# A change to a kernel

A Trainium2 kernel in raw Bass. Each change is traced through the code before it is run; then its result is given, and at the end why.

## The inputs

The reference program's inputs, by name, type and shape:

~~~text
L0_attn_x: float32 [16, 512, 256]
L0_attn_Wq: float32 [256, 256]
L0_attn_bq: float32 [256]
L0_attn_Wk: float32 [256, 256]
L0_attn_bk: float32 [256]
L0_attn_Wv: float32 [256, 256]
L0_attn_bv: float32 [256]
L0_attn_gamma: float32 [256]
L0_attn_beta: float32 [256]
L0_ffn_router_w: float32 [8, 256]
L0_ffn_experts_bias: float32 [8]
L0_ffn_w1: float32 [8, 256, 512]
L0_ffn_w3: float32 [8, 256, 512]
L0_ffn_w2: float32 [8, 512, 256]
L0_ffn_sw1: float32 [1, 256, 512]
L0_ffn_sw3: float32 [1, 256, 512]
L0_ffn_sw2: float32 [1, 512, 256]
~~~

## The kernel

This version passes the check below. Parts that the changes do not touch are left out, as marked.

~~~python
from contextlib import ExitStack
import concourse.bass as bass
from concourse import mybir
ALU = mybir.AluOpType
ACT = mybir.ActivationFunctionType
AX_X = mybir.AxisListType.X
F32 = mybir.dt.float32
R32 = mybir.dt.float32r
BF16 = mybir.dt.bfloat16
U32 = mybir.dt.uint32
I32 = mybir.dt.int32
P = 128
HIGH_BITS = 0xFFFFF000
MASKED = -float(2**32)
LN1_EPS, LN2_EPS = 1e-5, 1e-8
PART_PAIRS = [(0, 0), (1, 0), (0, 1), (1, 1), (0, 2), (2, 0)]
def await_(engine, sem, count):
    if not isinstance(count, int) or count > 0:
        engine.wait_ge(sem, count)
def chain(engine, sem, per_batch):
    at = [0, 0]
    def begin(batch):
        at[:] = [batch, 0]
    def mark(ins):
        at[1] += 1
        ins.then_inc(sem, 1)
    def link(ins):
        mark(ins)
        engine.wait_ge(sem, at[0] * per_batch + at[1])
    def end():
        assert at[1] == per_batch, tuple(at)
    return begin, mark, link, end
def attention_phase(nc, t, part_dram, xn_dram, rows_dram, top, place):
    B, S, C = t["x"].shape
    H = 16
    D = C // H
    NT = S // P
    NC = C // P
    HT = H // NC
    E = t["rw"].shape[0]
    NPAIR = len(PART_PAIRS)
    ROW_MASK = NPAIR * D
    ROWS_S = ROW_MASK + 1
    ROWS_ST = ROWS_S + 2
    GROUPS, GH = H // 4, 4
    HH = H // 2
    part_scr = nc.dram_tensor("part_scr", (2, 3, NC, P, S), BF16, kind="Internal").ap()
    mask_scr = nc.dram_tensor("mask_scr", (2, S), BF16, kind="Internal").ap()
    neg_scr = nc.dram_tensor("neg_scr", (2, 2 * HH, S), BF16, kind="Internal").ap()
    with ExitStack() as ctx:
        def sb(name, shape, dt=F32):
            return ctx.enter_context(nc.sbuf_tensor(name, shape, dt))
        def ps(name, shape, dt=F32):
            return ctx.enter_context(nc.psum_tensor(name, shape, dt))
        def sem(name):
            return ctx.enter_context(nc.semaphore(name))
# ... lines 57 to 114 left out
        AUG_DMAS = 2 * NPAIR + 2
# ... lines 116 to 126 left out
        NU = len(s_units)
# ... lines 128 to 133 left out
        NPV = GROUPS * NT
        K_BANK, V_BANK, O_BANK = (1, 0, 0, 1), (0, 1, 1, 0), (0, 0, 1, 0)
        K_AT = (9, 11, 15, 17)
        S0, V1, R0, Q1, T1, D1, R1, SH, SL, REM, T2, T3, ROOT, RD, NRD, DH, DL, SUM, MEAN = (
            2, 1, 0, 3, 4, 5, 6, 7, 8, 9, 10, 11, 12, 13, 14, 15, 16, 17, 18)
        TILE_ORDER = [t_ + NC * w for t_ in range(NC) for w in range(2)]
        def unit_view(bank, heads, width):
            return bank[:, 0:heads * width].rearrange("p (h k) -> p h k", h=heads)
        def iterations(engine, body):
            def static(i):
                body(i, i % 2, 1 <= i <= B, 0 <= i < B, 0 <= i + 1 < B, 0 <= i + 2 < B, 0 <= i + 3 < B)
            for i in range(-3, 2):
                static(i)
            with engine.Fori(1, B // 2 - 2) as pair:
                for par in range(2):
                    body(pair * 2 + par, par, True, True, True, True, True)
            for i in range(B - 4, B + 1):
                static(i)
        block = ctx.enter_context(nc.Block())
        @block.sync
        def _(sp):
# ... lines 155 to 157 left out
            sp.dma_start(wst[:, 2], t["wv"].rearrange("(c p) n -> p c n", p=P)).then_inc(w_in, 16)
            def load_x(b):
                sp.dma_start(x_sb[:], t["x"][b].rearrange("(t p) c -> p t c", p=P)).then_inc(x_in, 16)
            load_x(0)
            for dst, src in ((gamma_b, t["gamma"]), (beta_b, t["beta"]), (bv_b, t["bv"]), (rbias_b, t["rb"])):
                sp.dma_start(dst[:], src.rearrange("(a n) -> a n", a=1).to_broadcast([P, src.shape[0]])
                             ).then_inc(rows_in, 16)
            sp.dma_start(rw_sb[:], t["rw"]).then_inc(rows_in, 16)
            sp.dma_start(brow[:, 0:C], t["bq"].rearrange("(a n) -> a n", a=1)).then_inc(rows_in, 16)
            sp.dma_start(brow[:, C:2 * C], t["bk"].rearrange("(a n) -> a n", a=1)).then_inc(rows_in, 16)
            def store_norm(b):
                await_(sp, xn_ready, b + 1)
                sp.dma_start(xn_dram[b].rearrange("(t p) c -> p t c", p=P), xn[:]).then_inc(xn_stored, 16)
                for k in range(2):
                    sp.dma_start(rows_dram[b, k].rearrange("(p r) c -> p (r c)", p=P), zeros[:]).then_inc(cleared, 16)
            def store_parts(b, tt):
                if tt == 0:
                    for k in range(2):
                        await_(sp, aug_loaded[k], 16 * AUG_DMAS * b)
                for w in range(2):
                    await_(sp, b2_done, 2 * NC * b + 2 * tt + w + 1)
                    sp.dma_start(part_scr[w, :, tt].rearrange("a r n -> r a n"),
                                 parts[:, :, tt + NC * w, :]).then_inc(qk_written[tt], 16)
            def store_masks(b):
                await_(sp, mk_out, b + 1)
                sp.dma_start(mask_scr.rearrange("w (t p) -> (w t) p", p=P), mkT[:]).then_inc(mk_stored, 16)
            def load_aug(b, par, tt):
                heads = slice(HH * tt, HH * (tt + 1))
                for n, (qp, kp) in enumerate(PART_PAIRS):
                    for w, part, dst in ((0, qp, q_aug[par]), (1, kp, k_aug[par])):
                        sp.dma_start(dst[n * D:(n + 1) * D, heads].rearrange("d h n -> d (h n)"),
                                     part_scr[w, part, tt].rearrange("(d h) n -> d (h n)", h=HT)
                                     ).then_inc(aug_loaded[tt], 16)
                await_(sp, mk_stored, 16 * (b + 1))
                for w, dst in ((0, q_aug[par]), (1, k_aug[par])):
                    sp.dma_start(dst[ROW_MASK:ROW_MASK + 1, heads], mask_scr[w:w + 1].rearrange(
                        "p (o n) -> p o n", o=1).to_broadcast([1, HH, S])).then_inc(aug_loaded[tt], 16)
            def load_neg(b, par, tt):
                await_(sp, neg_out[tt], b + 1)
                sp.dma_start(neg_scr[tt], negT[:, tt]).then_inc(neg_stored[tt], 16)
                await_(sp, neg_stored[tt], 16 * (b + 1))
                sp.dma_start(q_aug[par][ROWS_S:ROWS_ST, HH * tt:HH * (tt + 1)].rearrange("a h n -> a (h n)"),
                             neg_scr[tt].rearrange("(a h) n -> a (h n)", a=2)).then_inc(neg_loaded[tt], 16)
            await_(sp, pads, 1)
            def body(i, par, tail, attend, maxima, project, norm):
# ... lines 203 to 220 left out
                if attend:
                    await_(sp, a2_ready, i)
                    await_(sp, xn_stored, 16 * (i + 1))
                    sp.dma_start(osum[:], xn_dram[i].rearrange("(t p) c -> p t c", p=P)).then_inc(res_in, 16)
                    sp.dma_start(res[:], t["x"][i].rearrange("(t p) c -> p t c", p=P)).then_inc(res_in, 16)
                if project:
# ... lines 227 to 236 left out
        @block.gpsimd
        def _(pool):
            gp = nc.gpsimd
            gp.memset(identf[:], 1.0).then_inc(consts, 1)
            gp.memset(cmaskf[:], 0.0).then_inc(consts, 1)
            gp.memset(half[:], 0.5).then_inc(consts, 1)
            gp.memset(one[:], 1.0).then_inc(consts, 1)
            await_(pool, consts, 4)
            gp.affine_select(out=identf[:], in_=identf[:], compare_op=ALU.is_equal, fill=0.0, base=0,
                             pattern=[[-1, P]], channel_multiplier=1).then_inc(consts, 1)
# ... lines 247 to 250 left out
            def second(b, k):
                u = TILE_ORDER[k]
                await_(pool, qf_ready, 2 * NC * b + k + 1)
                gp.tensor_tensor(r1[:, u], qf[:, u], parts[:, 0, u], ALU.subtract).then_inc(r1_done, 1)
            def third(b, k):
                u = TILE_ORDER[k]
                await_(pool, b1_done, 2 * NC * b + k + 1)
                gp.tensor_tensor(parts[:, 2, u], r1[:, u], parts[:, 1, u], ALU.subtract).then_inc(b2_done, 1)
            quot_begin, _, quot, quot_end = chain(pool, chain_quot, 5)
            def quotient(b):
# ... lines 261 to 264 left out
                product = r1[:, 0:2].rearrange("p a (t c) -> p (a t) c", c=C)
                await_(pool, q_ready, b + 1)
                await_(pool, b1_done, 2 * NC * b)
                quot(gp.tensor_tensor(ln_t[:], ln_q[:], high_root, ALU.mult))
                quot(gp.tensor_tensor(ln_t[:], ln_t[:], ln_a[:], ALU.subtract))
# ... lines 270 to 272 left out
                quot_end()
                await_(pool, xn_stored, 16 * b)
                await_(pool, xt_ps, NC * b)
                gp.tensor_tensor(xn[:], ln_q[:], product, ALU.add).then_inc(normed, 1)
            await_(pool, rows_in, 16 * 7)
            def body(i, par, tail, attend, maxima, project, norm):
                if tail:
                    await_(pool, res_in, 32 * i)
                    for q in range(NT):
                        gp.tensor_tensor(res[:, q], res[:, q], beta_b[:], ALU.add).then_inc(res_ready, 1)
                    await_(pool, o_normed, GROUPS * i)
                    gp.tensor_tensor(osum[:], osum[:], y[:], ALU.add).then_inc(osum_ready, 1)
                if project:
# ... lines 286 to 288 left out
                if tail:
                    await_(pool, v2_ready, i)
                    gp.tensor_tensor(sm2[:, 3], sm2[:, 2], half[:], ALU.pow).then_inc(s2_ready, 1)
                if project:
                    third(i + 2, 1)
                if norm:
                    await_(pool, v1_ready, i + 4)
                    gp.tensor_tensor(sm[:, 2], sm[:, 1], half[:], ALU.pow).then_inc(s1_ready, 1)
                if project:
                    second(i + 2, 2)
                if tail:
                    await_(pool, y_scaled, i)
                    await_(pool, res_ready, NT * i)
                    gp.tensor_tensor(y[:], y[:], res[:], ALU.add).then_inc(y_done, 1)
                if project:
# ... lines 304 to 309 left out
        @block.scalar
        def _(act):
            fn = nc.scalar.activation
            def exps(b, u):
                g, j, h, heads = st_units[u]
                w = S - P * j
                await_(act, st_scored, NU * b + u + 1)
                if u == first_unit[g, j]:
                    await_(act, pv_done, NPV * b + NT * g + j - 1)
                fn(pT[:, j % 2, h:h + heads, 0:w], unit_view(st_ps[u % 2], heads, w), ACT.Exp).then_inc(exp_done, 1)
            def copy_out(b, g):
                await_(act, pv_done, NPV * b + NT * (g + 1))
                await_(act, o_ps, GROUPS * b + g - 1)
                fn(oTs[:, g % 2], oT[g % 2][:], ACT.Copy).then_inc(ot_copied, 1)
            def copy_neg(b, tt):
                await_(act, neg_ps[tt], b + 1)
                await_(act, neg_stored[tt], 16 * b)
                fn(negT[:, tt], misc[1][0:2 * HH, 0:S // 2].bitcast(BF16), ACT.Copy).then_inc(neg_out[tt], 1)
            def x_high(b, c):
                await_(act, xt_ps, NC * b + c + 1)
                fn(xhl[:, 0, c], misc[1 - c][:], ACT.Copy).then_inc(xh_done, 1)
            def tile_out(b, k):
                u = TILE_ORDER[k]
                await_(act, qk_ps, 2 * NC * b + k + 1)
                if k == 0:
                    await_(act, b2_done, 2 * NC * b)
                await_(act, qk_written[k // 2], 32 * b)
                scale = float(D) ** -0.5 if u < NC else 1.0
                fn(parts[:, 0, u], misc[K_BANK[k]][:], ACT.Relu, bias=bcol[:, u:u + 1], scale=scale)
                fn(qf[:, u], misc[K_BANK[k]][:], ACT.Relu, bias=bcol[:, u:u + 1], scale=scale).then_inc(qf_ready, 1)
            await_(act, bcol_ok, 1)
            def body(i, par, tail, attend, maxima, project, norm):
                for s in range(NU):
# ... lines 343 to 348 left out
                    if s == 4 and maxima:
                        await_(act, v_out, NT * (i + 2))
                        await_(act, pv_done, NPV * i)
                        fn(v_aug[1 - par][:, :, :, 0:D], vtmp[:].rearrange("p t (h d) -> p t h d", h=H),
                           ACT.Relu).then_inc(vaug_done, 1)
# ... lines 354 to 357 left out
                    if s == 12 and tail:
                        await_(act, a2_ready, i)
                        for q in range(NT):
                            last = fn(junk[:, q], y[:, q], ACT.Square, accum_out=vs[:, q:q + 1])
# ... lines 362 to 364 left out
                    if s == 13 and project:
                        await_(act, mk_ps, i + 3)
                        await_(act, mk_stored, 16 * (i + 2))
                        fn(mkT[:], misc[1][0:2 * NT, 0:P // 2].bitcast(BF16), ACT.Copy).then_inc(mk_out, 1)
                    if s == 24 and attend:
# ... lines 370 to 372 left out
                    if s == 8 and norm:
                        await_(act, a_ready, i + 4)
                        fn(ln_t[:], ln_a[:], ACT.Square).then_inc(sq_done, 1)
                    if s == 35 and attend:
# ... lines 377 to 379 left out
        def _(dve):
# ... lines 381 to 402 left out
            setup(vec.tensor_tensor(wv[1][:, :, 0:C], wst[:, 2], wv[0][:, :, 0:C].bitcast(F32), ALU.subtract))
            await_(dve, rows_in, 16 * 7)
            for a in range(2):
                vec.tensor_copy(browp[:, C * a:C * (a + 1)].rearrange("o (t d h) -> o t d h", t=NC, h=HT),
# ... lines 407 to 419 left out
            def fold(src16, final, do):
                v = src16.rearrange("p t (a b) -> p t a b", b=4)
                t1 = tree1[:].rearrange("p t (a b) -> p t a b", b=4)
                do(vec.tensor_tensor(t1[:, :, 0], v[:, :, 0], v[:, :, 1], ALU.add))
                do(vec.tensor_tensor(t1[:, :, 1], v[:, :, 2], v[:, :, 3], ALU.add))
                fold4(t1[:, :, 0], t1[:, :, 1], final, do)
            def fold4(a, b, final, do):
                do(vec.tensor_tensor(tree2[:], a, b, ALU.add))
                t2 = tree2[:].rearrange("p t (a b) -> p t a b", b=2)
                do(vec.tensor_tensor(tree3[:], t2[:, :, :, 0], t2[:, :, :, 1], ALU.add))
                do(vec.tensor_tensor(final, tree3[:, :, 0], tree3[:, :, 1], ALU.add))
            def ln_mean(b):
                ln_begin(b)
                await_(dve, x_in, 16 * (b + 1))
                ln(vec.tensor_reduce(lanes[:], x_sb[:].rearrange("p t (k l) -> p t l k", l=16), AX_X, ALU.add))
            def ln_mean_fold(b):
                fold(lanes[:], sm[:, SUM], ln)
            def ln_centre(b):
                ln(vec.tensor_scalar(sm[:, MEAN], sm[:, SUM], 1.0 / C, None, ALU.mult))
                for i in range(NT):
                    last = vec.tensor_scalar(ln_a[:, i], x_sb[:, i], sm[:, MEAN, i:i + 1], None, ALU.subtract)
                last.then_inc(a_ready, 1)
            def ln_var(b):
                await_(dve, sq_done, b + 1)
                ln(vec.tensor_reduce(lanes[:, :, 0:8], ln_t[:].rearrange("p t (w k) -> p t w k", k=C // 8), AX_X,
                                     ALU.add))
            def ln_var_fold(b):
                fold4(lanes[:, :, 0:4], lanes[:, :, 4:8], sm[:, SUM], ln)
                vec.tensor_scalar(sm[:, V1], sm[:, SUM], 1.0 / C, LN1_EPS, ALU.mult, ALU.add).then_inc(v1_ready, 1)
            s = [sm[:, k] for k in range(20)]
            def ln_root(b):
                await_(dve, s1_ready, b + 1)
                ln(vec.reciprocal(s[R0], s[S0]))
                ln(vec.tensor_tensor(s[Q1], s[V1], s[R0], ALU.mult))
                ln(vec.tensor_tensor(s[T1], s[Q1], s[S0], ALU.add))
                ln(vec.tensor_scalar(s[D1], s[T1], 0.5, None, ALU.mult))
                ln_mark(vec.reciprocal(s[R1], s[D1]))
                ln(vec.tensor_scalar(s[SH].bitcast(U32), s[D1].bitcast(U32), HIGH_BITS, None, ALU.bitwise_and))
# ... lines 458 to 471 left out
            def ln_quotient(b):
                for i in range(NT):
                    last = vec.tensor_scalar(ln_q[:, i], ln_a[:, i], sm[:, RD, i:i + 1], None, ALU.mult)
                ln(last)
            def ln_quotient_bits(b):
                vec.tensor_scalar(ln_q[:].bitcast(U32), ln_q[:].bitcast(U32), HIGH_BITS, None, ALU.bitwise_and
                                  ).then_inc(q_ready, 1)
            def ln_masks(b):
                await_(dve, normed, b + 1)
                ln(vec.tensor_reduce(lanes[:], xn[:].rearrange("p t (k l) -> p t l k", l=16), AX_X, ALU.add))
            def ln_masks_end(b):
                fold(lanes[:], sm[:, SUM], ln)
                ln(vec.tensor_scalar(msk[:], sm[:, SUM], 0.0, None, ALU.not_equal))
                await_(dve, mk_ps, b)
                ln_mark(vec.tensor_scalar(mq[:, b], msk[:], 1.0, None, ALU.mult))
                ln_mark(vec.tensor_scalar(mk[:, 0], msk[:], 1.0, None, ALU.mult))
                vec.tensor_scalar(mk[:, 1], msk[:], 1.0, -MASKED, ALU.subtract, ALU.mult).then_inc(xn_ready, 1)
            def x_low(b, c):
                await_(dve, xh_done, NC * b + c + 1)
                vec.tensor_tensor(xhl[:, 1, c], misc[1 - c][:], xhl[:, 0, c].bitcast(F32), ALU.subtract
                                  ).then_inc(xl_done, 1)
            def second_part(b, k):
                await_(dve, r1_done, 2 * NC * b + k + 1)
                u = TILE_ORDER[k]
                vec.tensor_copy(parts[:, 1, u], r1[:, u]).then_inc(b1_done, 1)
            def values_out(b, q):
                await_(dve, v_ps, NT * b + q + 1)
                if q == 0:
                    await_(dve, vaug_done, b)
                    await_(dve, top_chain, 3 * b)
                bank = misc[V_BANK[q]]
                vec.tensor_tensor(vtmp[:, q], bank[:, 0:C], bv_b[:], ALU.add)
                vec.tensor_tensor(lg[:, q], bank[:, C:C + E], rbias_b[:], ALU.add).then_inc(v_out, 1)
            def find_top(b):
# ... lines 506 to 515 left out
                dve.wait_ge(top_chain, 3 * b + 2)
                vec.tensor_scalar(place[:, b], place8[:, :, 0:2], 1.0, None, ALU.mult).then_inc(top_chain, 1)
            def row_maximum(b, u):
                q, h, heads, keys = s_units[u]
                await_(dve, s_scored, NU * b + u + 1)
                vec.tensor_reduce(mx[:, q, h:h + heads], unit_view(s_ps[u % 2], heads, keys), AX_X, ALU.max
                                  ).then_inc(s_max, 2)
            def minus_maxima(b, tt):
                m = mx[:, :, HH * tt:HH * (tt + 1)]
                await_(dve, s_max, 2 * NU * b + 2 * NU2 * (tt + 1))
                await_(dve, neg_ps[tt], b)
                neg(vec.tensor_scalar(nm[:, tt, :, 0], m, -1.0, None, ALU.mult))
                vec.scalar_tensor_tensor(nm[:, tt, :, 1], m, -1.0, nm[:, tt, :, 0], ALU.mult, ALU.subtract
                                         ).then_inc(nm_ready[tt], 1)
            def normalise(b, g):
                await_(dve, o_ps, GROUPS * b + g + 1)
                await_(dve, o_normed, GROUPS * b + g)
                om = misc[O_BANK[g]][:].rearrange("p (t h e) -> p t h e", t=NT, h=GH)
                vec.reciprocal(rsum[:], om[:, :, :, D]).then_inc(chain_norm, 1)
                await_(dve, chain_norm, 2 * (GROUPS * b + g) + 1)
                vec.tensor_tensor(rsum[:], rsum[:], mq[:, b].rearrange("p (t o) -> p t o", o=1).to_broadcast(
                    [P, NT, GH]), ALU.mult).then_inc(chain_norm, 1)
                await_(dve, chain_norm, 2 * (GROUPS * b + g) + 2)
                yg = y[:, :, GH * D * g:GH * D * (g + 1)].rearrange("p t (h d) -> p t h d", h=GH)
                vec.tensor_tensor(yg, om[:, :, :, 0:D], rsum[:].rearrange("p t (h o) -> p t h o", o=1).to_broadcast(
                    [P, NT, GH, D]), ALU.mult).then_inc(o_normed, 1)
            s2 = [sm2[:, k] for k in range(9)]
            def out_centre(b):
                out_begin(b)
                await_(dve, osum_ready, b + 1)
                out(vec.tensor_reduce(s2[0], osum[:], AX_X, ALU.add))
                out(vec.tensor_scalar(s2[1], s2[0], 1.0 / C, None, ALU.mult))
            def out_subtract(b):
                for i in range(NT):
                    last = vec.tensor_scalar(y[:, i], osum[:, i], sm2[:, 1, i:i + 1], None, ALU.subtract)
                last.then_inc(a2_ready, 1)
            def out_variance(b):
                await_(dve, vs_done, b + 1)
                vec.tensor_scalar(s2[2], vs[:], 1.0 / C, LN2_EPS, ALU.mult, ALU.add).then_inc(v2_ready, 1)
            def out_scale(b):
                await_(dve, s2_ready, b + 1)
                out(vec.reciprocal(s2[4], s2[3]))
                out(vec.tensor_tensor(s2[5], s2[2], s2[4], ALU.mult))
                out(vec.tensor_tensor(s2[6], s2[5], s2[3], ALU.add))
                out(vec.tensor_scalar(s2[7], s2[6], 0.5, None, ALU.mult))
                out(vec.reciprocal(s2[8], s2[7]))
                out_end()
            def out_gamma(b):
                for i in range(NT):
                    last = vec.scalar_tensor_tensor(y[:, i], y[:, i], sm2[:, 8, i:i + 1], gamma_b[:], ALU.mult, ALU.mult)
                last.then_inc(y_scaled, 1)
# ... lines 567 to 632 left out
        def _(pe):
            mm, tp = nc.tensor.matmul, nc.tensor.transpose
            await_(pe, consts_dve, 1)
            await_(pe, rows_in, 16 * 7)
            for c in range(NC):
                last = tp(misc[0][:, E * c:E * (c + 1)], rw_sb[:, P * c:P * (c + 1)], identf[0:E, 0:E])
# ... lines 639 to 645 left out
            def three(out, lhs, rhs, first, last):
                for n, (a, c) in enumerate(((0, 0), (0, 1), (1, 0))):
                    ins = mm(out, lhs[a], rhs[c], start=first and n == 0, stop=last and n == 2)
                return ins
            def transposes(b, c):
                for i in range(NT):
                    last = tp(misc[1 - c][:, P * i:P * (i + 1)], xn[:, i, P * c:P * (c + 1)], identf[:])
                last.then_inc(xt_ps, 1)
            def project_tile(b, k):
                u = TILE_ORDER[k]
                for c in range(NC):
                    last = three(misc[K_BANK[k]][:], [w[:, c, u] for w in wqk], [xhl[:, a, c] for a in range(2)],
                                 c == 0, c == NC - 1)
                last.then_inc(qk_ps, 1)
            def values(b, q):
                for c in range(NC):
                    last = three(misc[V_BANK[q]][:, 0:C + E], [xhl[:, a, c, P * q:P * (q + 1)] for a in range(2)],
                                 [w[:, c] for w in wv], c == 0, c == NC - 1)
                last.then_inc(v_ps, 1)
            def mask_rows(b):
                tp(misc[1][0:2 * NT, 0:P // 2].bitcast(BF16), mk[:].rearrange("p a t -> p (a t)"), identb[:]
                   ).then_inc(mk_ps, 1)
            def row_scores(b, par, u):
                if u % NU2 == 0:
                    await_(pe, aug_loaded[u // NU2], 16 * AUG_DMAS * (b + 1))
                await_(pe, s_max, 2 * NU * b + 2 * (u - 1))
                q, h0, heads, keys = s_units[u]
                v = unit_view(s_ps[u % 2], heads, keys)
                for n in range(heads):
                    mm(v[:, n], q_aug[par][0:ROWS_S, h0 + n, P * q:P * (q + 1)], k_aug[par][0:ROWS_S, h0 + n, 0:keys],
                       start=True, stop=False)
                    last = mm(v[:, n, keys - P:keys], identb[:], cmask[:, 0], start=False, stop=True)
                last.then_inc(s_scored, 1)
            def maxima_rows(b, tt):
                await_(pe, nm_ready[tt], b + 1)
                for q in range(NT):
                    last = tp(misc[1][0:2 * HH, (P // 2) * q:(P // 2) * (q + 1)].bitcast(BF16),
                              nm[:, tt, q].rearrange("p a h -> p (a h)"), identb[:])
                last.then_inc(neg_ps[tt], 1)
            def column_scores(b, par, u):
                if u % NU2 == 0:
                    await_(pe, neg_loaded[u // NU2], 16 * (b + 1))
                await_(pe, exp_done, NU * b + u - 1)
                g, j, h0, heads = st_units[u]
                v = unit_view(st_ps[u % 2], heads, S - P * j)
                for n in range(heads):
                    h = GH * g + h0 + n
                    mm(v[:, n], k_aug[par][0:ROWS_ST, h, P * j:P * (j + 1)], q_aug[par][0:ROWS_ST, h, P * j:S],
                       start=True, stop=False)
                    last = mm(v[:, n, 0:P], identb[:], cmask[:, 1], start=False, stop=True)
                last.then_inc(st_scored, 1)
            def weigh(b, par, g, j):
                if (g, j) == (0, 0):
                    await_(pe, vaug_done, b + 1)
                await_(pe, exp_done, NU * b + last_unit[g, j] + 1)
                if j == 0:
                    await_(pe, ot_copied, GROUPS * b + g - 1)
                for n in range(GH):
                    last = mm(oT[g % 2][32 * n:32 * (n + 1), P * j:S], v_aug[par][:, j, GH * g + n],
                              pT[:, j % 2, n, 0:S - P * j], start=j == 0, stop=j == NT - 1,
                              tile_position=(0, 32 * n), skip_group_check=True)
                last.then_inc(pv_done, 1)
            def output_rows(b, g):
                await_(pe, ot_copied, GROUPS * b + g + 1)
                for i in range(NT):
                    last = tp(misc[O_BANK[g]][:, P * i:P * (i + 1)], oTs[:, g % 2, P * i:P * (i + 1)], identf[:])
                last.then_inc(o_ps, 1)
            def body(i, par, tail, attend, maxima, project, norm):
                for s in range(NU):
# ... lines 715 to 721 left out
                    if s == 4 and tail:
                        await_(pe, v_out, NT * (min(i + 2, B) if isinstance(i, int) else i + 2))
                        await_(pe, o_normed, GROUPS * i - 2)
                        output_rows(i - 1, 3)
# ... lines 726 to 798 left out
def routed_chunks(tokens, experts, size):
    return (2 * tokens + experts * (size - 1)) // size
def ffn_phase(nc, t, part_dram, xn_dram, rows_dram, top, place, out):
    B, S, C = t["x"].shape
    E, _, HID = t["w1"].shape
    NT, NC, NH = S // P, C // P, HID // P
    TILES = B * NT
    CHUNKS = routed_chunks(B * S, E, S)
    HALF = B // 2
    FIRST_R, FIRST_B, STEPS = HALF, HALF + CHUNKS, 2 * HALF + CHUNKS
    assert CHUNKS % 2 == 1 and HALF % 2 == 0 and HALF >= 6 and S & (S - 1) == 0
    PIECES = 6
    results_dram = nc.dram_tensor("expert_results", (CHUNKS * S, C), F32, kind="Internal").ap()
    row_list = rows_dram.rearrange("b k r c -> (b k r) c")
    with ExitStack() as ctx:
        def sb(name, shape, dt=F32):
            return ctx.enter_context(nc.sbuf_tensor(name, shape, dt))
        def ps(name, shape, dt=F32):
            return ctx.enter_context(nc.psum_tensor(name, shape, dt))
        def sem(name):
            return ctx.enter_context(nc.semaphore("f_" + name))
# ... lines 820 to 828 left out
        rows = sb("rows", [P, 4, NT, C])
# ... lines 830 to 849 left out
        rows_in, scattered = ([sem(f"{n}{i}") for i in range(4)] for n in ("rows_in", "scattered"))
# ... lines 851 to 856 left out
        N_CONSTS = 5 + E
        def known(v):
            return isinstance(v, int)
        def piece(q, par):
            if q < 4:
                a, c = q // 2, q % 2
                return w_up[par][0][:, a, c], w_up[par][1][:, a, c], w_raw[:, a, HID * c:HID * (c + 1)]
            m = NH // 2 * (q - 4)
            raw = w_raw[:, 2, C * m:C * (m + NH // 2)].rearrange("p (m n) -> p m n", n=C)
            return w_dn[par][0][:, m:m + NH // 2], w_dn[par][1][:, m:m + NH // 2], raw
        def first_half(engine, step):
            for c in range(4):
                step(c, c % 2, c)
            with engine.Fori(2, HALF // 2 - 1) as pair:
                for par in range(2):
                    step(pair * 2 + par, par, pair * 2 + par)
            for c in range(HALF - 2, HALF):
                step(c, c % 2, c)
        def routed(engine, step):
            for r in range(2):
                step(FIRST_R + r, r, r)
            with engine.Fori(1, CHUNKS // 2) as pair:
                for par in range(2):
                    r = pair * 2 + par
                    step(r + FIRST_R, par, r)
            step(FIRST_R + CHUNKS - 1, 0, CHUNKS - 1)
        def second_half(engine, step):
            for i in range(HALF):
                step(FIRST_B + i, (FIRST_B + i) % 2, i)
        def completed(i):
            return [0] if i == 0 else [2 * i - 1, 2 * i]
        block = ctx.enter_context(nc.Block())
        @block.sync
        def _(sp):
            expert_reg = ctx.enter_context(sp.register("expert"))
            def load_w(k, w1, w3, w2):
                if not known(k) or k:
                    sp.wait_ge(w_low, k * PIECES)
                for a, (w, parts) in enumerate(((w1, NC), (w3, NC), (w2, NH))):
                    sp.dma_start(w_raw[:, a].rearrange("p (c n) -> p c n", c=parts),
                                 w.rearrange("(c p) n -> p c n", p=P)).then_inc(w_in, 16)
            def load_shared(k):
                load_w(k, t["sw1"][0], t["sw3"][0], t["sw2"][0])
            def load_routed(r):
                sp.reg_load(expert_reg, chunk_expert[0:1, bass.ds(r, 1)])
                e = sp.snap(expert_reg)
                load_w(r + 1, *(t[n].rearrange("e c n -> (e c) n")[bass.ds(e * t[n].shape[1], t[n].shape[1]), :]
                                for n in ("w1", "w3", "w2")))
            def load_x(n, src):
                if not known(n) or n:
                    sp.wait_ge(xt_ps, NC * n)
                sp.dma_start(xr[:], src.rearrange("(t p) c -> p t c", p=P)).then_inc(xr_in, 16)
            def load_acc(c, par):
                if not known(c) or c >= 2:
                    sp.wait_ge(acc_in[par], 8 * (c - par))
                place_c = c if not known(c) else c % HALF
                sp.dma_start(acc[:, place_c], part_dram[c].rearrange("(t p) c -> p t c", p=P)
                             ).then_inc(acc_in[par], 16)
            def chunk_rows(r):
                return row_list[bass.ds(r * S, S), :]
            def store_result(r):
                sp.wait_ge(y_out, r + (FIRST_R + 1))
                sp.dma_start(results_dram[bass.ds(r * S, S), :].rearrange("(t p) c -> p t c", p=P), yo[:]
                             ).then_inc(y_stored, 16)
            def store_out(c):
                sp.wait_ge(final_done, c + 1)
                sp.dma_start(out[c].rearrange("(t p) c -> p t c", p=P), acc[:, c % HALF]).then_inc(stored, 16)
            def shared_step(n, par, c):
                load_acc(c, par)
                if not known(c) or c < HALF - 1:
                    load_x(n + 1, xn_dram[c + 1])
                if known(n) and n == 1:
                    sp.wait_ge(slots_ready, 1)
                    load_routed(0)
                if known(c) and c == HALF - 1:
                    for q in range(4):
                        sp.wait_ge(scattered[q], 16 * 2 * NT * (B // 4))
                    load_x(n + 1, chunk_rows(0))
                    load_routed(1)
            def routed_step(n, par, r):
                if known(r) and r == CHUNKS - 1:
                    load_x(n + 1, xn_dram[HALF])
                elif known(r) and r == CHUNKS - 2:
                    load_x(n + 1, chunk_rows(r + 1))
                else:
                    load_x(n + 1, chunk_rows(r + 1))
                if not known(r) or r:
                    store_result(r - 1)
            def weights_ahead(r):
                if known(r) and r == CHUNKS - 2:
                    load_shared(CHUNKS + 1)
                elif not known(r) or r < CHUNKS - 2:
                    load_routed(r + 2)
            load_shared(0)
            load_x(0, xn_dram[0])
            first_half(sp, shared_step)
            for r in range(2):
                routed_step(FIRST_R + r, r, r)
                weights_ahead(r)
            with sp.Fori(1, CHUNKS // 2 - 1) as pair:
                for par in range(2):
                    r = pair * 2 + par
                    routed_step(r + FIRST_R, par, r)
                    weights_ahead(r)
            for r in range(CHUNKS - 3, CHUNKS):
                routed_step(FIRST_R + r, r % 2, r)
                weights_ahead(r)
            def last_step(n, par, i):
                if i == 0:
                    store_result(CHUNKS - 1)
                if i < HALF - 1:
                    load_x(n + 1, xn_dram[HALF + i + 1])
                for c in completed(i):
                    store_out(c)
                sp.wait_ge(stored, 16 * (2 * i + 1))
                load_acc(HALF + i, i % 2)
            second_half(sp, last_step)
            store_out(B - 1)
            sp.wait_ge(stored, 16 * B)
        @block.gpsimd
        def _(pool):
            gp = nc.gpsimd
            gp.memset(ident[:], 1.0).then_inc(consts, 1)
            gp.memset(tri[:], 1.0).then_inc(consts, 1)
            gp.iota(chunk_at_i[:], pattern=[[S, CHUNKS]], base=0, channel_multiplier=0).then_inc(consts, 1)
            for k in range(E):
                gp.memset(iota[:, k:k + 1], float(k)).then_inc(consts, 1)
            pool.wait_ge(consts, 3 + E)
            gp.affine_select(out=ident[:], in_=ident[:], compare_op=ALU.is_equal, fill=0.0, base=0,
                             pattern=[[-1, P]], channel_multiplier=1).then_inc(consts, 1)
            gp.affine_select(out=tri[:], in_=tri[:], compare_op=ALU.is_ge, fill=0.0, base=-1,
                             pattern=[[1, P]], channel_multiplier=-1).then_inc(consts, 1)
            def cut_low(k, par):
                for q in range(PIECES):
                    high, low, raw = piece(q, par)
                    pool.wait_ge(w_high, k * PIECES + (q + 1))
                    gp.tensor_tensor(low, raw, high.bitcast(F32), ALU.subtract).then_inc(w_low, 1)
            def fetch(b):
                pool.dma_start(rows[:, b % 4], xn_dram[b].rearrange("(t p) c -> p t c", p=P)
                               ).then_inc(rows_in[b % 4], 16)
            def scatter(b):
                pool.wait_ge(rows_in[b % 4], 16 * (b // 4 + 1))
                for k in range(2):
                    for i in range(NT):
                        at = slot[:, k, NT * b + i:NT * b + i + 1]
                        gp.indirect_dma_start(row_list, bass.IndirectOffsetOnAxis(ap=at, axis=0), rows[:, b % 4, i],
                                              None).then_inc(scattered[b % 4], 16)
                if b + 3 < B:
                    if b:
                        pool.wait_ge(scattered[(b - 1) % 4], 16 * 2 * NT * ((b - 1) // 4 + 1))
                    fetch(b + 3)
            def gather(c):
                if c >= 2:
                    pool.wait_ge(final_done, c - 1)
                for k in range(2):
                    for i in range(NT):
                        at = slot[:, k, NT * c + i:NT * c + i + 1]
                        gp.indirect_dma_start(rows[:, 2 * (c % 2) + k, i], None, results_dram,
                                              bass.IndirectOffsetOnAxis(ap=at, axis=0)
                                              ).then_inc(gathered[c % 2], 16)
            cut_low(0, 0)
            for b in range(3):
                fetch(b)
            pool.wait_ge(slots_ready, 1)
            for b in range(B):
                scatter(b)
            cut_low(1, 1)
            routed(pool, lambda n, par, r: cut_low(r + 2, par))
            for q in range(4):
                pool.wait_ge(scattered[q], 16 * 2 * NT * (B // 4))
            pool.wait_ge(y_stored, 16 * CHUNKS)
            for c in range(B):
                gather(c)
        @block.scalar
        def _(act):
            fn = nc.scalar.activation
            def cut_high(k, par, pieces):
                for q in pieces:
                    high, _, raw = piece(q, par)
                    if q == 0:
                        act.wait_ge(w_in, 48 * (k + 1))
                    fn(high, raw, ACT.Copy).then_inc(w_high, 1)
            def tile(n, par, m):
                act.wait_ge(gu_ready, NH * n + m + 1)
                fn(sil[:, m % 2], gu[m % 2][:, 0], ACT.Silu).then_inc(silu_done, 1)
                act.wait_ge(h_done, NH * n + m + 1)
                fn(hid[par][0][:, m], hf[:, m % 2], ACT.Copy).then_inc(hh_done, 1)
            def x_high(n, par):
                for c in range(NC):
                    act.wait_ge(xt_ps, NC * n + c + 1)
                    fn(xc[par][:, 0, c], xt[:, c], ACT.Copy).then_inc(xh_done, 1)
            def step(n, par, k):
                tile(n, par, 0)
                if k is not None:
                    cut_high(k, par, (0, 1))
                tile(n, par, 1)
                if not known(n) or n < STEPS - 1:
                    x_high(n + 1, 1 - par)
                if k is not None:
                    cut_high(k, par, (2, 3))
                    act.wait_ge(y_ready, n)
                    cut_high(k, par, (4, 5))
                tile(n, par, 2)
                tile(n, par, 3)
            act.wait_ge(diff_ready, 1)
            fn(gate[:, 1], gate[:, 0], ACT.Exp).then_inc(exp_ready, 1)
            cut_high(0, 0, range(PIECES))
            x_high(0, 0)
            first_half(act, lambda n, par, c: step(n, par, 1 if known(n) and n == HALF - 1 else None))
            routed(act, lambda n, par, r: step(n, par, r + 2))
            second_half(act, lambda n, par, i: step(n, par, None))
        @block.vector
        def _(dve):
            vec = nc.vector
            _, mark, link, _ = chain(dve, route_chain, 0)
            tops, places = (v[:].rearrange("p b t k -> p (b t) k") for v in (top, place))
            wide = [P, TILES, E]
            vec.memset(ones[:], 1.0)
            vec.tensor_tensor(gate[:, 0], tops[:, :, 1], tops[:, :, 0], ALU.subtract).then_inc(diff_ready, 1)
            dve.wait_ge(consts, N_CONSTS)
            for a in range(2):
# ... lines 1078 to 1090 left out
            mark(vec.tensor_tensor(ranks, scan[:, cur], earlier, ALU.add))
            link(vec.tensor_scalar(small[:, 0], scan[:, cur, TILES - 1], float(S - 1), None, ALU.add))
            link(vec.tensor_tensor(ranks, ranks, of_tile, ALU.subtract))
            link(vec.tensor_copy(small_i[:], small[:, 0]))
# ... lines 1095 to 1117 left out
            dve.wait_ge(exp_ready, 1)
            link(vec.tensor_scalar(gate[:, 2], gate[:, 1], 1.0, None, ALU.add))
            link(vec.reciprocal(gate[:, 3], gate[:, 2]))
            link(vec.tensor_tensor(gate[:, 4], gate[:, 1], gate[:, 3], ALU.mult))
            def tile(n, par, m):
                if not known(n) or NH * n + m >= 2:
                    dve.wait_ge(hl_done, NH * n + (m - 1))
                dve.wait_ge(silu_done, NH * n + m + 1)
                vec.tensor_tensor(hf[:, m % 2], sil[:, m % 2], gu[m % 2][:, 1], ALU.mult).then_inc(h_done, 1)
                dve.wait_ge(hh_done, NH * n + m + 1)
                vec.tensor_tensor(hid[par][1][:, m], hf[:, m % 2], hid[par][0][:, m].bitcast(F32), ALU.subtract
                                  ).then_inc(hl_done, 1)
            def x_low(n, par):
                for c in range(NC):
                    dve.wait_ge(xh_done, NC * n + c + 1)
                    vec.tensor_tensor(xc[par][:, 1, c], xt[:, c], xc[par][:, 0, c].bitcast(F32), ALU.subtract
                                      ).then_inc(xl_done, 1)
            def add_shared(n, c, par):
                dve.wait_ge(y_ready, n + 1)
                dve.wait_ge(acc_in[par], 8 * (c - par) + 16)
                at = acc[:, c] if not known(c) else acc[:, c % HALF]
                vec.tensor_tensor(at, yp[:], at, ALU.add).then_inc(y_out, 1)
            def copy_result(n, r):
                dve.wait_ge(y_ready, n + 1)
                if not known(r) or r:
                    dve.wait_ge(y_stored, 16 * r)
                vec.tensor_copy(yo[:], yp[:]).then_inc(y_out, 1)
            def step(n, par, last_result):
                tile(n, par, 0)
                last_result()
                tile(n, par, 1)
                if not known(n) or n < STEPS - 1:
                    x_low(n + 1, 1 - par)
                tile(n, par, 2)
                tile(n, par, 3)
            def shared_step(n, par, c):
                step(n, par, lambda: add_shared(n - 1, c - 1, 1 - par) if not known(n) or n else None)
            def routed_step(n, par, r):
                if known(r) and r == 0:
                    step(n, par, lambda: add_shared(n - 1, HALF - 1, 1))
                else:
                    step(n, par, lambda: copy_result(n - 1, r - 1))
            def complete(c, results):
                dve.wait_ge(gathered[c % 2], 16 * 2 * NT * (c // 2 + 1))
                dve.wait_ge(y_out, results)
                for k in range(2):
                    for i in range(NT):
                        at = acc[:, c % HALF, i]
                        last = vec.scalar_tensor_tensor(at, rows[:, 2 * (c % 2) + k, i],
                                                        gate[:, 3 + k, NT * c + i:NT * c + i + 1], at,
                                                        ALU.mult, ALU.add)
                    if k == 0:
                        last.then_inc(final_chain, 1)
                        dve.wait_ge(final_chain, c + 1)
                last.then_inc(final_done, 1)
            def last_step(n, par, i):
                if i == 0:
                    step(n, par, lambda: copy_result(n - 1, CHUNKS - 1))
                else:
                    step(n, par, lambda: add_shared(n - 1, HALF + i - 1, (HALF + i - 1) % 2))
                for c in completed(i):
                    complete(c, n)
            x_low(0, 0)
            first_half(dve, shared_step)
            routed(dve, routed_step)
            second_half(dve, last_step)
            add_shared(STEPS - 1, B - 1, 1)
            complete(B - 1, STEPS)
        @block.tensor
        def _(pe):
            mm, tp = nc.tensor.matmul, nc.tensor.transpose
            PRODUCTS = ((0, 0), (0, 1), (1, 0))
            def transposes(n):
                pe.wait_ge(xr_in, 16 * (n + 1))
                if not known(n) or n:
                    pe.wait_ge(xl_done, NC * n)
                for c in range(NC):
                    for i in range(NT):
                        last = tp(xt[:, c, P * i:P * (i + 1)], xr[:, i, P * c:P * (c + 1)], ident[:])
                    last.then_inc(xt_ps, 1)
            def up(n, m, par, wpar):
                if not known(n) or NH * n + m >= 2:
                    pe.wait_ge(h_done, NH * n + (m - 1))
                for a in range(2):
                    k = 0
                    for c in range(NC):
                        for x, y in PRODUCTS:
                            last = mm(gu[m % 2][:, a], w_up[wpar][x][:, a, c, P * m:P * (m + 1)], xc[par][:, y, c],
                                      start=k == 0, stop=k == 3 * NC - 1)
                            k += 1
                last.then_inc(gu_ready, 1)
# ... lines 1209 to 1222 left out
            def down_parity(k, par):
                return k % 2 if known(k) else 1 - par
            def step(n, par, k, k_last):
                wpar = k % 2 if known(k) else 1 - par
                pe.wait_ge(w_low, PIECES * k + 4)
                pe.wait_ge(xl_done, NC * (n + 1))
                up(n, 0, par, wpar)
                if not known(n) or n:
                    down(n - 1, 1 - par, k_last)
                up(n, 1, par, wpar)
                if not known(n) or n < STEPS - 1:
                    transposes(n + 1)
                up(n, 2, par, wpar)
                up(n, 3, par, wpar)
# ... lines 1237 to 1247 left out
def program(nc, t, out):
    B, S, C = t["x"].shape
    E, NT = t["rw"].shape[0], S // P
    part_dram = nc.dram_tensor("attention_sum", (B, S, C), F32, kind="Internal").ap()
    xn_dram = nc.dram_tensor("layernorm_rows", (B, S, C), F32, kind="Internal").ap()
    rows_each = -(-routed_chunks(B * S, E, S) * S // (2 * B * P)) * P
    rows_dram = nc.dram_tensor("expert_rows", (B, 2, rows_each, C), F32, kind="Internal").ap()
    with nc.sbuf_tensor("top", [P, B, NT, 2], F32) as top, nc.sbuf_tensor("place", [P, B, NT, 2], F32) as place:
        attention_phase(nc, t, part_dram, xn_dram, rows_dram, top, place)
        ffn_phase(nc, t, part_dram, xn_dram, rows_dram, top, place, out)
_INS = {"x": "L0_attn_x", "wq": "L0_attn_Wq", "bq": "L0_attn_bq", "wk": "L0_attn_Wk", "bk": "L0_attn_bk",
# ... lines 1259 to 1261 left out
def kernel(**inputs):
# ... lines 1263 to 1268 left out
    for short, name in _INS.items():
        a = _np.ascontiguousarray(inputs[name])
        arrays[f"in_{name}_dram"] = a
        args[short] = nc.dram_tensor(f"in_{name}_dram", a.shape, _mybir.dt.from_np(a.dtype), kind="ExternalInput").ap()
    out = nc.dram_tensor("out_0_dram", args["x"].shape, F32, kind="ExternalOutput").ap()
# ... lines 1274 to 1277 left out
~~~

## The check

Each version is built for the chip and then run in the instruction-level simulator with its race detector on. The run must end, and the outputs must be finite and agree with the reference within bounds. A version can fail by a data race, a semaphore race, a deadlock, NaN or inf, wrong values, a read of memory that it has not written, or a refusal by the build. The simulator fills memory that was never written with NaN and refuses most reads of bytes that still belong to an earlier tile.

## Change 1, to the kernel above

~~~diff
--- before.py
+++ after.py
@@ -921,10 +921,18 @@
             def store_out(c):
                 sp.wait_ge(final_done, c + 1)
                 sp.dma_start(out[c].rearrange("(t p) c -> p t c", p=P), acc[:, c % HALF]).then_inc(stored, 16)
+            def fetch(b, quarter):
+                if not known(b) or b >= 4:
+                    sp.wait_ge(scattered[quarter], 8 * NT * (b - quarter))
+                sp.dma_start(rows[:, quarter], xn_dram[b].rearrange("(t p) c -> p t c", p=P)
+                             ).then_inc(rows_in[quarter], 16)
             def shared_step(n, par, c):
                 load_acc(c, par)
                 if not known(c) or c < HALF - 1:
                     load_x(n + 1, xn_dram[c + 1])
+                if not known(c) or 0 < c < HALF - 1:
+                    for k in range(2):
+                        fetch(2 * c + (2 + k), (2 * par + 2 + k) % 4)
                 if known(n) and n == 1:
                     sp.wait_ge(slots_ready, 1)
                     load_routed(0)
@@ -949,6 +957,8 @@
                     load_routed(r + 2)
             load_shared(0)
             load_x(0, xn_dram[0])
+            for b in range(4):
+                fetch(b, b)
             first_half(sp, shared_step)
             for r in range(2):
                 routed_step(FIRST_R + r, r, r)
@@ -964,8 +974,9 @@
             def last_step(n, par, i):
                 if i == 0:
                     store_result(CHUNKS - 1)
-                if i < HALF - 1:
-                    load_x(n + 1, xn_dram[HALF + i + 1])
+                    load_x(n + 1, xn_dram[HALF + 1])
+                if i < HALF - 2:
+                    load_x(n + 2, xn_dram[HALF + i + 2])
                 for c in completed(i):
                     store_out(c)
                 sp.wait_ge(stored, 16 * (2 * i + 1))
@@ -991,9 +1002,6 @@
                     high, low, raw = piece(q, par)
                     pool.wait_ge(w_high, k * PIECES + (q + 1))
                     gp.tensor_tensor(low, raw, high.bitcast(F32), ALU.subtract).then_inc(w_low, 1)
-            def fetch(b):
-                pool.dma_start(rows[:, b % 4], xn_dram[b].rearrange("(t p) c -> p t c", p=P)
-                               ).then_inc(rows_in[b % 4], 16)
             def scatter(b):
                 pool.wait_ge(rows_in[b % 4], 16 * (b // 4 + 1))
                 for k in range(2):
@@ -1001,10 +1009,6 @@
                         at = slot[:, k, NT * b + i:NT * b + i + 1]
                         gp.indirect_dma_start(row_list, bass.IndirectOffsetOnAxis(ap=at, axis=0), rows[:, b % 4, i],
                                               None).then_inc(scattered[b % 4], 16)
-                if b + 3 < B:
-                    if b:
-                        pool.wait_ge(scattered[(b - 1) % 4], 16 * 2 * NT * ((b - 1) // 4 + 1))
-                    fetch(b + 3)
             def gather(c):
                 if c >= 2:
                     pool.wait_ge(final_done, c - 1)
@@ -1015,12 +1019,11 @@
                                               bass.IndirectOffsetOnAxis(ap=at, axis=0)
                                               ).then_inc(gathered[c % 2], 16)
             cut_low(0, 0)
-            for b in range(3):
-                fetch(b)
             pool.wait_ge(slots_ready, 1)
             for b in range(B):
+                if b == B - 1:
+                    cut_low(1, 1)
                 scatter(b)
-            cut_low(1, 1)
             routed(pool, lambda n, par, r: cut_low(r + 2, par))
             for q in range(4):
                 pool.wait_ge(scattered[q], 16 * 2 * NT * (B // 4))
@@ -1062,7 +1065,7 @@
             fn(gate[:, 1], gate[:, 0], ACT.Exp).then_inc(exp_ready, 1)
             cut_high(0, 0, range(PIECES))
             x_high(0, 0)
-            first_half(act, lambda n, par, c: step(n, par, 1 if known(n) and n == HALF - 1 else None))
+            first_half(act, lambda n, par, c: step(n, par, 1 if known(n) and n == HALF - 2 else None))
             routed(act, lambda n, par, r: step(n, par, r + 2))
             second_half(act, lambda n, par, i: step(n, par, None))
         @block.vector
@@ -1142,13 +1145,15 @@
                 if not known(r) or r:
                     dve.wait_ge(y_stored, 16 * r)
                 vec.tensor_copy(yo[:], yp[:]).then_inc(y_out, 1)
-            def step(n, par, last_result):
+            def step(n, par, last_result, between=None):
                 tile(n, par, 0)
                 last_result()
                 tile(n, par, 1)
                 if not known(n) or n < STEPS - 1:
                     x_low(n + 1, 1 - par)
                 tile(n, par, 2)
+                if between:
+                    between()
                 tile(n, par, 3)
             def shared_step(n, par, c):
                 step(n, par, lambda: add_shared(n - 1, c - 1, 1 - par) if not known(n) or n else None)
@@ -1174,9 +1179,9 @@
                 if i == 0:
                     step(n, par, lambda: copy_result(n - 1, CHUNKS - 1))
                 else:
-                    step(n, par, lambda: add_shared(n - 1, HALF + i - 1, (HALF + i - 1) % 2))
-                for c in completed(i):
-                    complete(c, n)
+                    step(n, par, lambda: add_shared(n - 1, HALF + i - 1, (HALF + i - 1) % 2),
+                         lambda: complete(completed(i)[0], n))
+                complete(completed(i)[-1], n)
             x_low(0, 0)
             first_half(dve, shared_step)
             routed(dve, routed_step)
~~~

### Trace

1. The hunks in order.
 - SP `fetch(b, quarter)`: a new DMA from `xn_dram[b]` into `rows[:, quarter]`. It waits on `scattered[quarter]` and increments `rows_in[quarter]`.
 - SP `shared_step`: two fetches per trip for 0 < c < HALF-1.
 - SP prologue: `fetch(b, b)` for b = 0..3.
 - SP `last_step`: `load_x` runs one step further ahead (`xr`, `xr_in`, `xt_ps`).
 - Pool: its `fetch` and the refetch in `scatter` go, together with the wait on `scattered[(b - 1) % 4]`.
 - Pool: `cut_low(1, 1)` moves ahead of `scatter(B - 1)`.
 - ACT `first_half`: k=1 is passed at n == HALF-2 instead of HALF-1 (`w_high`, `w_up`, `w_dn`).
 - DVE: `step` takes `between`; the first `complete` of a last step runs between tiles 2 and 3.

2. Do the fetches cover every b once and hit the right quarter? The prologue does 0..3 into quarters 0..3. Trip c=1 has par=1: b=4,5 and quarters (2+2)%4=0 and 1. Trip c=2 has par=0: b=6,7, quarters 2 and 3. Middle trip c=5: b=12,13, quarters 0 and 1. The last, c=HALF-2, has par 0: b=B-2,B-1, quarters 2 and 3, which is right since the asserted even HALF makes B a multiple of 4. So the set is complete.

3. Is a quarter refilled before its scatter has read it? For b=4 the wait is 8·NT·4 = 32·NT on `scattered[0]`. One `scatter` adds 2·NT·16 = 32·NT there. The next scatter on that quarter, `scatter(4)`, cannot be issued until `pool.wait_ge(rows_in[b % 4], 16 * (b // 4 + 1))` sees the new fetch, so no other increments fill the count. The full-count wait means all those DMAs landed. The removed Pool wait is thus replaced for every b >= 4, and b=3 goes to a quarter not used before.

4. Can SP stall for ever at c=1, where the fetch stands before `sp.wait_ge(slots_ready, 1)`? `scatter(0)` needs `rows_in[0]`, from the prologue, and `slots_ready`, which comes from DVE's routing; the incrementing line is left out. Pool's prior `cut_low(0, 0)` needs the first weights, already issued by `load_shared(0)`. Nothing printed there needs an SP instruction after the fetch.

5. `last_step`: at i=0 `load_x(FIRST_B+1)` follows the `load_x(FIRST_B)` issued in the last routed step, then `load_x(FIRST_B+2)` waits for `xt_ps` = NC·(FIRST_B+2), the transposes of FIRST_B+1, made in PE step FIRST_B. `store_out(0)` comes after, and PE step FIRST_B does not need it. The last extra load, i=HALF-3, is `xn_dram[B-1]`. Indices are in range, and every n is loaded once.

6. `between`: at i=1 `complete(1, n)` waits `y_out` >= n. `last_result()` earlier in the same `step` supplies it. For i=0 only the trailing call runs, with c=0. For i>0 the pair 2i-1, 2i keeps its order, so `final_chain` counts c+1 still follow. `gathered` for c depends on `final_done` c-1, an earlier completion. Closed.

7. The earlier cut, in ACT. The call is `step(n, par, 1 if known(n) and n == HALF - 2 else None)`, and `step` does `cut_high(k, par, (0, 1))`, so the buffer half is the step's own `par`. Which parity is that now? `first_half` ends with `for c in range(HALF - 2, HALF): step(c, c % 2, c)`, and the assertion is `HALF % 2 == 0`. Formerly n=HALF-1 gave par=1, agreeing with k=1. Now n=HALF-2 gives par=0. ACT therefore executes `cut_high(1, 0, ...)`: `piece(q, 0)` yields `w_up[0][0]` and `w_dn[0][0]` as outputs.

8. Who else uses parity 0 then? The shared weights were put there by `cut_high(0, 0, range(PIECES))` and `cut_low(0, 0)`. PE's `up` reads `w_up[wpar][x]` with `wpar = k % 2` for known k. The PE calls that pass k are left out, but during the first half only k=0 has `w_low` counts of 6, and only parity 0 has been filled. So the PE reads `w_up[0]` throughout steps 0..HALF-1.

9. Is there an order between ACT's write and those reads? In step n=HALF-2, ACT runs `tile(n, par, 0)`, whose waits are `gu_ready` >= NH·n+1 and `h_done` >= NH·n+1. That orders it after `up(n, 0)` only. Then `cut_high` q=0 waits `w_in` >= 96, supplied by `load_routed(0)` from SP step 1, and writes `w_up[0][0][:, 0, 0]`. PE's `up(n, 1)` reads `w_up[0][x][:, a, c, ...]` over all a and c. Its only printed wait is `h_done` >= NH·n, which the previous step meets. Neither its `w_low` wait (4) nor its `xl_done` wait at step start concerns this write. `hh_done` from ACT comes before the cut. Nothing printed in `down` is visible, but no semaphore counted after the cut reaches `up(n, 1)` in its visible part; and even if one did, `up(n, 2)`, `up(n, 3)` and step HALF-1 would read overwritten weights. The Trainium architecture page warns that engines run in parallel and synchronise only through semaphores, so this write and read stand unordered.

10. The Pool side. `cut_low(1, 1)` waits `w_high` >= 7..12, which ACT's misplaced cut does raise, then reads `high` from `piece(q, 1)`, that is `w_up[1][0]`. No ACT instruction has filled it: the k=0 cut used parity 0, and the next write to parity 1 is `cut_high(3, 1, ...)` at r=1. So Pool reads bytes nobody wrote under that name (G), and the routed chunk with k=1 would multiply them. Values would be wrong too. Pool reaches it only after `scatter(B-2)`, whose rows come from an SP fetch of step HALF-2, so its place against the PE read depends on timing.

11. Cut moved before `scatter(B - 1)`: its last pieces need `act.wait_ge(y_ready, n)` with n=HALF-2, met by the PE in that same step. SP's wait for all `scattered` comes at c=HALF-1. No cycle shows.

12. Weighing. The fetch, prefetch and `complete` moves close. The ACT move by one step flips the buffer parity on every schedule. First consequence: ACT overwrites the shared high parts in `w_up[0]` while the PE, unordered, reads them in `up(HALF-2, 1)`. The unwritten read of `w_up[1][0]` is the rival for first report; wrong values would follow. The forecast is a data race on the shared weights.

Verdict before the run: it fails with a data race (chance of passing: 3 in 100).

### Result

The version failed with a data race.

~~~text
RaceCondition: Single-core race (core 0)
READ(w_up_h0) without proper synchronization with prior op WRITE(w_up_h0) which is Activation instruction #1144, but this READ is only synchronized with Activation instructions through #1141.
Prior Instruction I-11872 : ACT Activation wait:S[f_w_in]>=96 out=[dt.float32r@w_up_h0_set:[[2048, 128], [1, 512]]] in=[dt.float32@w_raw_set:[[3072, 128], [1, 512]], 0, 1, 0] func=ActivationFunctionType.Copy  update:S[f_w_high]++1
Current Instruction I-13885 :  PE Matmult wait:S[f_h_done]>=24 out=[dt.float32@gu1_set:[[1024, 128], [1, 512]]] in=[dt.float32r@xc0_set:[[2048, 128], [1, 512]], dt.float32r@w_up_h0_set+128:[[2048, 128], [1, 128]]] start_tensor_calc=True stop_tensor_calc=False tile_size=(128, 128) tile_position=(0, 0) 
~~~

## Trying a fix

Steps 7 to 9 found this. The prior `w_up_h0` write is ACT's `cut_high(1, 0, ...)`, waiting `f_w_in` >= 96. The PE reader's `f_h_done` >= 24 fits `up(6, 1)` with NH = 4 and n = HALF-2. The repair must take the buffer parity from k, keeping the earlier cut.

~~~diff
--- before.py
+++ after.py
@@ -1050,14 +1050,15 @@
                     fn(xc[par][:, 0, c], xt[:, c], ACT.Copy).then_inc(xh_done, 1)
             def step(n, par, k):
+                wpar = k % 2 if known(k) else par
                 tile(n, par, 0)
                 if k is not None:
-                    cut_high(k, par, (0, 1))
+                    cut_high(k, wpar, (0, 1))
                 tile(n, par, 1)
                 if not known(n) or n < STEPS - 1:
                     x_high(n + 1, 1 - par)
                 if k is not None:
-                    cut_high(k, par, (2, 3))
+                    cut_high(k, wpar, (2, 3))
                     act.wait_ge(y_ready, n)
-                    cut_high(k, par, (4, 5))
+                    cut_high(k, wpar, (4, 5))
                 tile(n, par, 2)
                 tile(n, par, 3)
~~~

For k=1 the cut now fills the parity-1 buffers, unused until the first routed chunk and the ones `cut_low(1, 1)` reads. In routed steps k = r + 2 shares the parity of r, so nothing changes there. Counts of `w_high` and `w_low` stay the same. The remaining risk is a second fault in the SP fetches, the `xr` prefetch or the moved `complete`; their printed waits close, but some PE lines are left out. Chance of passing: 88 in 100.

The patched version passed the check.

The run confirms that the patched version passes the whole check, so the check found no second fault behind the first; it was not run on a chip. The patch cures the fault, since the cut no longer writes the half that the PE is reading and fills the one that `cut_low(1, 1)` reads, and it adds no wait. It gives up none of the change. The parity could equally be chosen inside `cut_high`. The other hunks passed together, and no run tested one of them alone.

## Why change 1 failed

The rule is that the buffer half must follow the weight set's index k, as the PE's `wpar = k % 2` does, and not the step that happens to run the cut. It comes from the code, and the message shows the conflict. Before the change, n=HALF-1 was odd, so par equalled k % 2.

A chip would be harmed (not run). The engines run in parallel and synchronise only through semaphores, according to the Trainium architecture page, and later `up` calls would multiply replaced weights.

The trace in hindsight. Step 7 decided it by finding that the one-step move flips `par`; step 9 named the very pair in the message.

Step 8 is false in "only k=0 has `w_low` counts of 6". `cut_low(1, 1)` now precedes `scatter(B - 1)`, whose count SP awaits before `load_x(n + 1, chunk_rows(0))`, needed by the PE's `transposes(8)` in step 7 of the kernel's loop. So `w_low` reaches 12 within the first half. By then Pool has also written the low parts of parity 1, so "only parity 0 has been filled" is false as well.

Step 8's k=0 for the PE, step 4's source of `slots_ready` and step 11's `y_ready` rest on left-out lines. The message confirms that the PE read `w_up_h0`. Step 10's unwritten `w_up[1][0]` is gone in the patched version, where `cut_high` gets `wpar` = 1 for k=1. Its pass also supports the closings in steps 2 to 6 and 11.

To carry over. When a call is moved to another trip of a double-buffered loop, recompute which half it writes: if the half comes from the step's parity while the consumer uses the item's index, a shift by one step puts the data in the wrong half, here the buffer still being read.
